# A change to a kernel

A Trainium2 kernel in Tile. Each change is traced through the code before it is run; then its result is given, and at the end why.

## The inputs

The reference program's inputs, by name, type and shape:

~~~text
x: float32 [8, 64, 512]
ctx_1024: float32 [8, 1601, 512]
mask_1x1xSxS2_ik0: int32 [1, 1, 64, 1601]
L0_xattn_Wq: float32 [512, 512]
L0_xattn_bq: float32 [512]
L0_xattn_Wk: float32 [512, 512]
L0_xattn_bk: float32 [512]
L0_xattn_Wv: float32 [512, 512]
L0_xattn_bv: float32 [512]
L0_xattn_Wo: float32 [512, 512]
L0_xattn_bo: float32 [512]
L0_attn_norm_w: float32 [512]
L0_attn_norm_b: float32 [512]
L0_attn_fast_in_w: float32 [2048, 512]
L0_attn_fast_conv_w: float32 [1024, 4]
L0_attn_fast_conv_b: float32 [1024]
L0_attn_fast_x_w: float32 [96, 1024]
L0_attn_fast_dtp_w: float32 [1024, 64]
L0_attn_fast_dtp_b: float32 [1024]
L0_attn_fast_A_log: float32 [1024, 16]
L0_attn_fast_D: float32 [1024]
L0_attn_fast_mout_w: float32 [512, 1024]
L0_attn_slow_in_w: float32 [2048, 512]
L0_attn_slow_conv_w: float32 [1024, 4]
L0_attn_slow_conv_b: float32 [1024]
L0_attn_slow_x_w: float32 [96, 1024]
L0_attn_slow_dtp_w: float32 [1024, 64]
L0_attn_slow_dtp_b: float32 [1024]
L0_attn_slow_A_log: float32 [1024, 16]
L0_attn_slow_D: float32 [1024]
L0_attn_slow_mout_w: float32 [512, 1024]
L0_attn_track_weights: float32 [2]
L0_attn_proj_w: float32 [512, 512]
L0_attn_proj_b: float32 [512]
L0_ffn_Wr: float32 [512, 8]
L0_ffn_br: float32 [8]
L0_ffn_W1: float32 [8, 512, 2048]
L0_ffn_b1: float32 [8, 2048]
L0_ffn_g1: float32 [8, 2048]
L0_ffn_be1: float32 [8, 2048]
L0_ffn_W2: float32 [8, 2048, 512]
L0_ffn_b2: float32 [8, 512]
L0_ffn_g2: float32 [8, 512]
L0_ffn_be2: float32 [8, 512]
~~~

## The kernel

This version passes the check below. Parts that the changes do not touch are left out, as marked.

~~~python
import math
from contextlib import ExitStack
import concourse.bass as bass
import concourse.tile as tile
from concourse import mybir
from concourse.ap import dram_disjoint_views
from concourse.masks import make_identity, make_upper_triangular
from concourse._compat import with_exitstack
F32 = mybir.dt.float32
I32 = mybir.dt.int32
AF = mybir.ActivationFunctionType
ALU = mybir.AluOpType
AX = mybir.AxisListType
PSUM = bass.MemoryType.PSUM
P = 128
B, S, D = 8, 64, 512
T = B * S
NT = T // P
ND = D // P
SK = 1601
H, HD = 16, 32
WIN = SK // 4
DI, NS, R = 1024, 16, 64
NCH = DI // P
DCONV = 4
# ... lines 26 to 32 stand in the diff
_COLS = {}
_n = 0
for _name, _w in (
    [("bq", ND), ("bk", ND), ("bv", ND), ("nw", ND), ("nb", ND)]
    + [(f"{k}{t}", w) for t in range(2) for k, w in (("cw", NCH * DCONV), ("cb", NCH), ("dtb", NCH), ("D", NCH), ("Al", NCH * NS))]
# ... lines 38 to 42 left out
def perceiver_block(ctx: ExitStack, tc: tile.TileContext, a: dict, out: bass.AP):
    nc = tc.nc
    keep = tc.keep_in_program_order
    const = ctx.enter_context(tc.tile_pool(name="const", bufs=1))
    small = ctx.enter_context(tc.tile_pool(name="small", bufs=2))
    xr = const.tile([P, NT, D], F32, name="xr")
    vec = const.tile([P, NVEC], F32, name="vec")
    nc.gpsimd.dma_start(vec, a["vec"])
    ident = const.tile([P, P], F32, name="ident")
    make_identity(nc, ident)
    eps = const.tile([P, 1], F32, name="eps")
    nc.gpsimd.memset(eps, EPS)
    one = const.tile([P, 1], F32, name="one")
    nc.gpsimd.memset(one, 1.0)
    mean_f = const.tile([P, P], F32, name="mean_f")
# ... lines 58 to 61 left out
    def rstd_of(var, n):
        std = small.tile([P, n], F32, tag=f"std{n}", name="std")
        nc.scalar.activation(std, var, AF.Sqrt, bias=eps)
        rs = small.tile([P, n], F32, tag=f"rs{n}", name="rs")
        nc.vector.reciprocal(rs, std)
        return rs
    def layernorm_chunk(dst, src):
        st = small.tile([P, 6], F32, tag="lcst", name="lcst")
        mv = small.tile([P, 2], F32, tag="lcmv", name="lcmv")
        nc.vector.bn_stats(st, src)
        nc.vector.bn_aggr(mv, st)
        rs = small.tile([P, 1], F32, tag="lcrs", name="lcrs")
        nc.scalar.activation(rs, mv[:, 1:2], AF.Ln, bias=eps)
        nc.scalar.activation(rs, rs, AF.Exp, scale=-0.5)
# ... lines 76 to 78 left out
        nc.vector.tensor_tensor(r2, rs, rs, ALU.mult)
        nc.vector.tensor_scalar(r2, r2, var, 1.5, ALU.mult, ALU.add)
        nc.vector.tensor_tensor(rs, rs, r2, ALU.mult)
        nc.vector.tensor_scalar(dst, src, mv[:, 0:1], rs, ALU.subtract, ALU.mult)
    def layernorm(dst, src):
        st = small.tile([P, NT, 6], F32, tag="lnst", name="lnst")
        mv = small.tile([P, NT, 2], F32, tag="lnmv", name="lnmv")
        for c in range(NT):
            nc.vector.bn_stats(st[:, c, :], src[:, c, :])
            nc.vector.bn_aggr(mv[:, c, :], st[:, c, :])
        rs = rstd_of(mv[:, :, 1], NT)
        for c in range(NT):
            nc.vector.tensor_scalar(
                dst[:, c, :], src[:, c, :], mv[:, c, 0:1], rs[:, c : c + 1], ALU.subtract, ALU.mult
            )
    def transposed(pool, dst, src, tag="mm"):
        for m in range(ND):
            tp = pool.tile([P, NT, P], F32, tag=tag, name="tp")
            for c in range(NT):
                nc.tensor.transpose(tp[:, c, :], src[:, c, m * P : (m + 1) * P], ident)
            nc.vector.tensor_copy(dst[m], tp.rearrange("p c x -> p (c x)"))
    def combined_tables():
        keep(nc.scalar.preload_act_table_set("natural_log_exp_and_others"))
    tw = const.tile([P, 2], F32, name="tw")
    an = const.tile([P, 2, NCH * NS], F32, name="an")
    def track_constants():
        nc.gpsimd.dma_start(tw, a["tw"].partition_broadcast(P))
# ... lines 106 to 108 left out
        nc.scalar.activation(tw, tw, AF.Exp, bias=twm, accum_out=tws)
        twr = small.tile([P, 1], F32, tag="twr", name="twr")
        nc.vector.reciprocal(twr, tws)
        nc.vector.tensor_scalar(tw, tw, twr, None, ALU.mult)
        for t in range(2):
# ... lines 114 to 119 stand in the diff
        mask = pool.tile([P, half], I32, name="mask")
        ends = pool.tile([P, 2, half], F32, name="ends")
        far = pool.tile([P, 2], F32, name="far")
        wide_x = a["x"].rearrange("(c p) d -> p c d", p=P)
        for h in range(2):
            rows = slice(h * S, (h + 1) * S)
            o = h * (SK - half)
            keep(nc.sync.dma_start(mask[rows, :], a["mask"][:, o : o + half]))
            nc.gpsimd.iota(
                ends[rows, 0, :], [[1, half]], base=o + 1, channel_multiplier=0, allow_small_or_imprecise_dtypes=True
            )
        for c in range(NT):
            keep(nc.sync.dma_start(xr[:, c, :], wide_x[:, c, :]))
        nc.gpsimd.tensor_scalar(ends[:, 1, :], ends[:, 0, :], -1.0, float(SK + 1), ALU.mult, ALU.add)
# ... lines 134 to 139 left out
        keep(nc.sync.dma_start(wq, a["wq"].rearrange("(k p) e -> p k e", p=P)))
        fp = psum.tile([P, 2, P], F32, tag="tp", name="fp")
        for i in range(2):
            nc.tensor.matmul(fp[:1, i, :], far[:, i : i + 1], ident, start=True, stop=True)
        most = pool.tile([1, 2], F32, name="wmost")
        nc.vector.tensor_reduce(most, fp[:1], AX.X, ALU.max)
# ... lines 146 to 150 left out
        nc.vector.tensor_scalar(res[:, 0:1], most[:, 1:2], -1.0, big + SK, ALU.mult, ALU.add)
        nc.vector.tensor_scalar(res[:, 0:1], res[:, 0:1], float(SK - WIN), None, ALU.min)
        nc.vector.tensor_tensor(most[:, 0:1], most[:, 0:1], res[:, 0:1], ALU.subtract)
        nc.vector.tensor_scalar(most[:, 0:1], most[:, 0:1], big + WIN, None, ALU.is_gt)
        nc.vector.tensor_tensor(res[:, 1:2], res[:, 1:2], most[:, 0:1], ALU.max)
        nc.vector.tensor_copy(found, res)
        return nc.values_load(
            found[0:1, 0:1],
            engines=[mybir.EngineType.SP],
            min_val=0,
# ... lines 161 to 166 stand in the diff
        SBLK = [(o, min(512, W - o)) for o in range(0, W, 512)]
        with ExitStack() as ctx:
            dram = ctx.enter_context(tc.tile_pool(name="dram", bufs=1, space=bass.MemoryType.DRAM))
# ... lines 170 to 176 stand in the diff
            xs, xws, dtws, xdbs, bcs = [None, None], {}, {}, {}, {}
            mbr = None
            pinned = [False]
            def later(dma):
                if pinned[0]:
                    keep(dma)
            def weights(name, src):
                w = mbr.tile([P, 2 * D], F32, tag="w", bufs=4, name=name)
# ... lines 185 to 190 left out
            def in_product(ip, iw, u, o=0, n=T):
                for k in range(ND):
                    nc.tensor.matmul(
                        ip, iw[:, k, u * P : (u + 1) * P], oT[k][:, o : o + n], start=(k == 0), stop=(k == ND - 1)
# ... lines 195 to 201 left out
            def convolved(t, c, ip, o=0, n=T, begun=False):
                x, ip = (v.rearrange("p (b s) -> p b s", s=S) for v in (xs[t][c][:, o : o + n], ip))
                w = c * DCONV + DCONV - 1
                if not begun:
                    keep(nc.vector.tensor_scalar(x, ip, col(f"cw{t}", w), col(f"cb{t}", c), ALU.mult, ALU.add))
                for d in range(1, DCONV):
                    keep(
# ... lines 209 to 229 left out
            with tc.tile_pool(name="at1", bufs=1) as at1, tc.tile_pool(name="at2", bufs=2) as at2, tc.tile_pool(
                name="pa", bufs=2, space=PSUM
            ) as pa:
# ... lines 233 to 244 left out
                def in_window(v):
                    return v if general else v[:, bass.ds(first, W)]
                if not general:
                    first = window(at1, pa, wq)
                z0 = at1.tile([P, ROWS * D // P // 16], F32, name="z0")
                nc.gpsimd.memset(z0, 0.0)
                def clear(e):
                    for rows in (x_rows, y_rows):
                        flat = rows[e * ROWS : (e + 1) * ROWS, :].rearrange("r d -> (r d)").rearrange("(p u x) -> p u x", p=P, u=16)
                        src = z0.rearrange("p (u x) -> p u x", u=1).to_broadcast([P, 16, ROWS * D // P // 16])
                        keep((nc.scalar if general else nc.sync).dma_start(flat, src))
                def load_ctx(b):
                    tiles = []
                    for k in range(ND):
                        t = at3.tile([P, W], F32, tag="ctx", bufs=6 if general else 6 * ND, name=f"ctx_{b}_{k}")
                        dma = nc.sync.dma_start(t, in_window(a["ctx"][b, k * P : (k + 1) * P, :]))
                        if not general:
                            keep(dma)
                        tiles.append(t)
                    return tiles
                ctxs = [] if general else [load_ctx(0)]
                onec = at1.tile([P, 2 * HD], F32, name="onec")
                nc.gpsimd.memset(onec, 1.0)
                madd = at1.tile([P, W], F32, name="madd")
                rsc = at1.tile([P, 1], F32, name="rsc")
                mint = at2.tile([P, W], I32, tag="sc", bufs=4, name="mint")
                for hh in range(2):
                    keep(nc.sync.dma_start(mint[hh * S : (hh + 1) * S, :], in_window(a["mask"])))
# ... lines 273 to 275 left out
                nc.vector.tensor_scalar(madd, madd, -1.0, -NEG * math.sqrt(HD), ALU.add, ALU.mult)
                qbds = [at1.tile([P, ND, 2 * S], F32, name=f"qbd{i}") for i in range(2)]
                for q in qbds:
                    nc.gpsimd.memset(q, 0.0)
# ... lines 280 to 286 stand in the diff
                    layernorm_chunk(xn[:, c, :], xr[:, c, :])
                transposed(pa, xnT, xn, tag="tp")
                for ec in range(ND):
                    qp = pa.tile([P, T], F32, tag="mm", bufs=3, name="qp")
# ... lines 291 to 294 left out
                nc.gpsimd.dma_start(bo, a["bo"].partition_broadcast(P))
                for c in range(NT):
                    nc.gpsimd.tensor_tensor(xr[:, c, :], xr[:, c, :], bo, ALU.add)
                wo = at1.tile([P, ND, D], F32, tag="wqo" if general else "wo", name="wo")
                keep(nc.sync.dma_start(wo, a["wo"].rearrange("(k p) e -> p k e", p=P)))
                if not general:
                    ctxs += [load_ctx(b) for b in range(1, B)]
                    for e in range(E):
                        clear(e)
                def query(b):
                    for r in range(4):
                        rows = slice(r * HD, (r + 1) * HD)
                        hh = r % 2
                        nc.gpsimd.tensor_copy(qbds[b % 2][rows, :, hh * S : (hh + 1) * S], qT[rows, :, b * S : (b + 1) * S])
                def project_k(b, ctx_t, kts):
                    for ec in range(ND):
                        kt = at1.tile([P, W], F32, tag="kt", bufs=5 if general else 8, name=f"kt_{b}_{ec}")
                        kts.append(kt)
                        for o, n in SBLK:
                            kp = pa.tile([P, 512], F32, tag="mm", bufs=3, name="kp")
# ... lines 315 to 324 left out
                def project_v(b, ctx_t, vts):
                    for j in range(KC):
                        n = min(P, W - j * P)
                        vt = vtile(f"vt_{b}_{j}")
                        vts.append(vt)
                        vp = pa.tile([P, D], F32, tag="mm", bufs=3, name="vp")
# ... lines 331 to 340 left out
                    ap_ = pa.tile([P, D], F32, tag="mm", bufs=3, name="ap")
# ... lines 342 to 348 left out
                def normed(c, l1):
                    tp = pa.tile([P, ND, P], F32, tag="tp", name="tpl")
# ... lines 351 to 356 left out
                def scores(b, ec, kts, beside):
# ... lines 358 to 361 left out
                    for i, (o, n) in enumerate(SBLK):
                        sps = pa.tile([P, 2, 512], F32, tag="sp", bufs=1, name="sp")
                        for g in range(2):
                            r0 = g * 2 * HD
# ... lines 366 to 394 left out
                def values(b, ec, vts, scs, rsms):
                    op = pa.tile([P, 2, P], F32, tag="op", bufs=1, name="op")
                    ats, dgs = [], []
                    for g in range(2):
                        at = at2.tile([P, KC, P], F32, tag="at", name="at")
                        for j0 in range(0, KC, 4):
                            js = range(j0, min(j0 + 4, KC))
                            tp = pa.tile([P, 4, P], F32, tag="tp", name="atp")
# ... lines 403 to 405 left out
                            full = [j for j in js if W - j * P >= P]
                            if full:
                                eng = nc.scalar.copy if j0 == 4 else nc.vector.tensor_copy
# ... lines 409 to 431 left out
                    for r in range(4):
                        rows = slice(r * HD, (r + 1) * HD)
# ... lines 434 to 436 left out
                REST = W % P
                VR = 2 * HD // 2
                def rest_v(g):
# ... lines 440 to 444 left out
                    vp = pa.tile([P, D], F32, tag="mm", bufs=3, name="vpr")
                    for k in range(ND):
                        nc.tensor.matmul(vp, rest[:, k, :], wv[:, k, :], start=(k == 0), stop=(k == ND - 1))
                    vt = at1.tile([P, D], F32, tag="vr", bufs=2, name="vr")
                    nc.scalar.copy(vt, vp)
                    return vt
                def narrow_v(b, vts, vrs):
                    for j in range(KC - 1):
                        vt = vtile(f"vt_{b}_{j}")
                        vts.append(vt)
                        vp = pa.tile([P, D], F32, tag="mm", bufs=3, name="vp")
# ... lines 456 to 464 left out
                def narrow_scores(b, ec, kts):
                    scs = []
                    sps = pa.tile([P, 2, 512], F32, tag="sp", bufs=1, name="sp")
                    for g in range(2):
                        r0 = g * 2 * HD
# ... lines 470 to 485 left out
                def narrow_values(b, ec, vts, vr, scs, beside):
                    r0 = b % 4 * VR
                    op = pa.tile([P, P], F32, tag="op", bufs=1, name="op")
                    ats = []
                    for g in range(2):
                        at = at2.tile([P, KC, P], F32, tag="at", name="at")
                        tp = pa.tile([P, KC, P], F32, tag="tp", name="atp")
# ... lines 493 to 501 left out
                    for j in range(KC):
                        rows = slice(0, P) if j < KC - 1 else slice(r0, r0 + REST)
# ... lines 504 to 513 left out
                    for r in range(4):
                        rows = slice(r * HD, (r + 1) * HD)
# ... lines 516 to 518 left out
                def narrow():
# ... lines 520 to 525 left out
                    for b in range(B):
                        last = b == B - 1
# ... lines 528 to 568 left out
                            ip = pa.tile([P, 512], F32, tag="mm", bufs=3, name="ipe")
# ... lines 570 to 579 left out
                for b in range(B if general else 0):
                    last = b == B - 1
# ... lines 582 to 592 left out
                    for ec in range(ND):
# ... lines 594 to 600 left out
                        if b > 0 and b % 2 == 0:
                            if ec == 1:
                                l1 = out_product(b // 2 - 1)
                            elif ec == 2:
# ... lines 605 to 611 left out
                    if last:
# ... lines 613 to 617 left out
                for q in range(2):
                    ip = pa.tile([P, 4, P], F32, tag="mm", bufs=3, name="ipl")
# ... lines 620 to 622 left out
                def begin(c):
                    w = c * DCONV + DCONV - 1
                    keep(nc.scalar.activation(
# ... lines 626 to 629 left out
                for c in range(NCH):
                    convolved(0, c, ips[c], LATE, P, begun=True)
                    if c + 2 < NCH:
                        begin(c + 2)
                    keep(nc.scalar.activation(xs[0][c], xs[0][c], AF.Silu))
                    x_product(xd, 0, c)
# ... lines 636 to 652 stand in the diff
            ) as pm:
                xs[1] = [mb1.tile([P, T], F32, name=f"x1_{c}") for c in range(NCH)]
                pb = mb1.tile([P, D], F32, tag="e", name="pb")
                nc.gpsimd.dma_start(pb, a["proj_b"].partition_broadcast(P))
                for c in range(NT):
                    nc.gpsimd.tensor_tensor(xr[:, c, :], xr[:, c, :], pb, ALU.add)
# ... lines 659 to 663 left out
                def bank(name):
                    return pm.tile([P, T], F32, tag="mm", name=name)
                def load_bc(t, n):
                    bcd, tiles = bcs[t]
                    tiles[n] = mb1.tile([P, 2, 2, T], F32, tag="bc", bufs=NS // 2 + 1, name=f"bc{t}_{n}")
                    nc.sync.dma_start(
                        tiles[n].rearrange("p o n t -> p o (n t)"),
                        bcd[:, n : n + 2, :].rearrange("o n t -> o (n t)").partition_broadcast(P),
# ... lines 672 to 676 left out
                def dt_act(t, c, dp):
                    e = mb1.tile([P, T], F32, tag="e", name="e")
                    keep(nc.scalar.activation(e, dp, AF.Abs, bias=col(f"dtb{t}", c)))
                    r = mb1.tile([P, T], F32, tag="r", name="r")
                    keep(nc.scalar.activation(r, dp, AF.Relu, bias=col(f"dtb{t}", c)))
                    return e, r
                def dt_log(e):
                    keep(nc.scalar.activation(e, e, AF.Exp, scale=-1.0))
                    lu = mb1.tile([P, T], F32, tag="lu", name="lu")
                    keep(nc.scalar.activation(lu, e, AF.Ln, bias=one))
# ... lines 687 to 709 left out
                def beside(t, c):
# ... lines 711 to 785 left out
                    else:
                        parts = [(0, c // 2, c % 2)] + ([(1, c - 4, 0)] if c >= 4 else [])
# ... lines 788 to 810 left out
                for t in range(2):
                    for c in range(NCH):
# ... lines 813 to 816 left out
                        yp = None
                        for n in range(0, NS, 2):
# ... lines 819 to 839 left out
                            keep(nc.vector.tensor_tensor(hc, hs, bc[:, 1], ALU.mult))
                            if due is not None:
                                due()
                                due = None
                            if n == 0:
                                yp = pm.tile([P, T], F32, tag="yp", name="yp")
                                nc.tensor.matmul(yp, dgd, xs[t][c], start=True, stop=False)
                            for j in range(2):
                                nc.tensor.matmul(yp, ident, hc[:, j, :], start=False, stop=(n + j == NS - 1))
                            for job in jobs[n // 2]:
                                job()
                        def due(t=t, c=c, yp=yp):
                            keep(nc.vector.tensor_tensor(xs[t][c], yp, zs[c % 2], ALU.mult))
# ... lines 853 to 855 left out
                for m in range(ND):
                    if m == ND - 1:
                        mos.append(weights("mo", a["slow_mout_w"][:, m * P : (m + 1) * P]))
                    cp = cps[m // 2][:, m % 2, :]
                    for i in range(4, NCH):
                        nc.tensor.matmul(cp, mos[m][:, i, :], xs[1][i], start=(i == 4), stop=(i == NCH - 1))
                    nc.vector.scalar_tensor_tensor(comb[m], cp, tw[:, 1:2], comb[m], ALU.mult, ALU.add)
                pws = [mb1.tile([P, D], F32, name=f"pw{k}", tag=("r", "lu", "u1", "pw")[k]) for k in range(ND)]
                for k in range(ND):
                    nc.sync.dma_start(pws[k], a["proj_w"][k * P : (k + 1) * P, :])
                for c in range(NT):
                    pp = pm.tile([P, D], F32, tag=("mm", "yp")[c % 2], name="pp")
                    for k in range(ND):
                        nc.tensor.matmul(pp, comb[k][:, c * P : (c + 1) * P], pws[k], start=(k == 0), stop=(k == ND - 1))
                    nc.vector.tensor_tensor(xr[:, c, :], xr[:, c, :], pp, ALU.add)
            mbx.close()
            with ExitStack() as moe:
# ... lines 873 to 886 stand in the diff
                    if p == 0:
                        return v[0]
                    d = v[bass.ds(turn[p], 1)]
                    return d.rearrange("o x -> (o x)") if len(v.shape) == 2 else d.rearrange("o x y -> (o x) y")
                def load_w1(p):
                    ws = []
                    for k in range(ND):
                        w = mo1.tile([P, F], F32, tag="w1", bufs=8, name=f"w1_{p}_{k}")
                        nc.sync.dma_start(w, of_turn(a["w1"][:, k * P : (k + 1) * P, :], p))
                        ws.append(w)
                    return ws
                def load_w2(p):
                    ws = []
                    for q in range(NQ):
                        w = mo1.tile([P, 4, D], F32, tag="w2", bufs=6, name=f"w2_{p}_{q}")
                        nc.sync.dma_start(
                            w, of_turn(a["w2"][:, q * D : (q + 1) * D, :], p).rearrange("(k p) f -> p k f", p=P)
# ... lines 904 to 907 left out
                xgT0 = mo1.tile([P, ND, CAP], F32, name="xgT0")
                with tc.tile_pool(name="mor", bufs=1) as mor:
                    xT = mor.tile([P, NT, D], F32, name="xT")
                    pr = mor.tile([P, NT, E], F32, name="pr")
                    for c in range(NT):
                        st = small.tile([P, 6], F32, tag="lnst1", name="lnst1")
                        nc.vector.bn_stats(st, xr[:, c, :])
                        mv = small.tile([P, 2], F32, tag="lnmv1", name="lnmv1")
                        nc.vector.bn_aggr(mv, st)
                        rs = rstd_of(mv[:, 1:2], 1)
                        nc.vector.tensor_scalar(l3[:, c, :], xr[:, c, :], mv[:, 0:1], rs, ALU.subtract, ALU.mult)
                        tp = pe.tile([P, D], F32, tag="tp", name="tp3")
                        for k in range(ND):
                            nc.tensor.transpose(tp[:, k * P : (k + 1) * P], l3[:, c, k * P : (k + 1) * P], ident)
                        nc.vector.tensor_copy(xT[:, c, :], tp)
                        rp = pe.tile([P, E], F32, tag="yp", name="rp")
# ... lines 924 to 932 left out
                    def tiny(name):
                        return mor.tile([P, NT], F32, name=name)
                    def wide(name, n=NT):
                        return mor.tile([P, n, E], F32, name=name)
                    left = wide("left")
                    hots, tops = [], []
                    for i in range(2):
# ... lines 940 to 945 left out
                        first = tiny(f"first{i}")
# ... lines 947 to 958 left out
                    rank = pe.tile([P, NT + 1, E], F32, tag="mm", name="rank")
                    nc.tensor.matmul(rank[:, :NT, :], before, chose, start=True, stop=False)
                    nc.tensor.matmul(rank[:, :NT, :], ones, upto[:, :NT, :], start=False, stop=True)
                    count = pe.tile([P, E], F32, tag="mm", name="count")
# ... lines 963 to 968 left out
                    for c in range(NT):
                        nc.vector.tensor_scalar(take[:, c, :], iota, place0[:, c : c + 1], None, ALU.is_equal)
                    for k in range(ND):
                        gp = pe.tile([P, CAP], F32, tag=("tp", "yp")[k % 2], name="gp")
# ... lines 973 to 977 left out
                    key = mor.tile([P, E], F32, name="key")
                    nc.vector.scalar_tensor_tensor(key, count, float(E), iota[:, :E], ALU.mult, ALU.subtract)
                    others = E - 1
                    more = mor.tile([P, others, others], F32, name="more")
                    nc.vector.tensor_tensor(
# ... lines 983 to 985 left out
                        ALU.is_gt,
                    )
                    pos = mor.tile([P, E], F32, name="pos")
                    nc.vector.memset(pos[:, 0:1], 0.0)
                    nc.vector.tensor_reduce(pos[:, 1:], more, AX.X, ALU.add)
                    nc.vector.tensor_scalar(pos[:, 1:], pos[:, 1:], 1.0, None, ALU.add)
                    at_turn = mor.tile([1, E, E], F32, name="at_turn")
                    nc.vector.tensor_tensor(
                        at_turn,
                        pos[:1].rearrange("p (o e) -> p o e", o=1).to_broadcast([1, E, E]),
                        iota[:1, :E].rearrange("p (e o) -> p e o", o=1).to_broadcast([1, E, E]),
                        ALU.is_equal,
                    )
                    nc.vector.tensor_tensor(
                        at_turn, at_turn, iota[:1, :E].rearrange("p (o e) -> p o e", o=1).to_broadcast([1, E, E]), ALU.mult
                    )
                    order_f = mor.tile([1, E], F32, name="order_f")
                    nc.vector.tensor_reduce(order_f, at_turn, AX.X, ALU.add)
                    nc.vector.tensor_copy(order, order_f)
# ... lines 1005 to 1012 stand in the diff
                        at_row = wide(f"at_row{i}")
                        nc.vector.tensor_tensor(at_row, hots[i], row, ALU.mult)
                        slot_f = tiny(f"slot_f{i}")
                        nc.vector.tensor_reduce(slot_f, at_row, AX.X, ALU.add)
                        nc.vector.tensor_copy(slots[i], slot_f)
                    for c in range(NT):
                        for i in range(2):
                            nc.gpsimd.indirect_dma_start(
                                x_parts[c * 2 + i],
                                bass.IndirectOffsetOnAxis(ap=slots[i][:, c : c + 1], axis=0),
                                l3[:, c, :],
                                None,
                            )
                    most_f = mor.tile([P, 1], F32, name="most_f")
                    nc.vector.tensor_tensor(room, count, room, ALU.subtract)
# ... lines 1028 to 1033 stand in the diff
                    ls = tiny("ls")
                    nc.vector.tensor_reduce(ls, ex, AX.X, ALU.add)
                    nc.vector.reciprocal(ls, ls)
                    nc.vector.tensor_tensor(ex, ex, over_e(ls), ALU.mult)
                    den = tiny("den")
                    final = mor.tile([P, E], F32, name="final")
                    nc.vector.tensor_scalar(final, pos, float(E - 1), None, ALU.is_equal)
                    its = wide("its")
                    for i in range(2):
                        pick = wide(f"pick{i}")
                        nc.vector.tensor_tensor(pick, ex, hots[i], ALU.mult)
# ... lines 1045 to 1051 stand in the diff
                        nc.vector.tensor_tensor(gone, past, hots[i], ALU.mult)
                        nc.vector.tensor_reduce(over[i], gone, AX.X, ALU.add)
                        nc.vector.tensor_tensor(over[i], over[i], gates[i], ALU.mult)
                        mine = share if i == 0 else tiny("mine")
                        nc.vector.tensor_tensor(its, hots[i], over_c(final), ALU.mult)
                        nc.vector.tensor_reduce(mine, its, AX.X, ALU.add)
                        nc.vector.tensor_tensor(mine, mine, gates[i], ALU.mult)
                    nc.vector.tensor_tensor(share, share, mine, ALU.add)
                    place7 = tiny("place7")
# ... lines 1061 to 1063 left out
                    for c in range(NT):
                        give = mor.tile([P, P], F32, tag="give", bufs=2, name="give")
                        nc.vector.tensor_scalar(
                            give, iota[:, :P], place7[:, c : c + 1], share[:, c : c + 1], ALU.is_equal, ALU.mult
                        )
                        gp = pe.tile([P, P], F32, tag=("tp", "yp")[c % 2], name="gp7")
                        nc.tensor.transpose(gp, give, ident)
                        nc.scalar.copy(put[:, c * P : (c + 1) * P], gp)
                for p in range(1, E):
                    turn[p] = nc.values_load(
                        order[0:1, p : p + 1],
                        engines=[mybir.EngineType.SP, mybir.EngineType.Pool],
                        min_val=0,
                        max_val=E - 1,
                        skip_runtime_bounds_check_because="an expert's number, or a sum of none",
                    )
                mo2 = moe.enter_context(tc.tile_pool(name="mo2", bufs=2))
                NQ = NF // 4
                def fetch(p, s0, n):
                    xg = mo2.tile([P, 2, D], F32, tag="xg", name="xg")
                    for u, (o, m) in enumerate(parts(n)):
                        r0 = p * ROWS + s0 + o
                        nc.gpsimd.dma_start(xg[:m, u, :], x_rows[r0 : r0 + m, :])
                    xgT = mo2.tile([P, ND, CAP], F32, tag="xgT", name="xgT")
                    for k in range(0, ND, 2):
                        tp = pe.tile([P, 2, CAP], F32, tag="yp", name="xtp")
# ... lines 1090 to 1109 left out
                def up(hf, st):
# ... lines 1111 to 1114 left out
                    for i in range(hf * NF // 2, (hf + 1) * NF // 2):
                        hp = pe.tile([P, CAP], F32, tag="mm", name="hp")[:, :n]
                        for k in range(ND):
                            nc.tensor.matmul(
                                hp,
                                st["w1"][k][:, i * P : (i + 1) * P],
# ... lines 1121 to 1125 left out
                    summed("mean", st, hf, h[:, hf * 8 : hf * 8 + 8, :])
                def center(hf, st):
                    n = st["n"]
                    h = st["h"][:, hf * 8 : hf * 8 + 8, :]
                    nc.vector.tensor_tensor(h, h, over_f(st["mean"], n), ALU.subtract)
                    sq = mo1.tile([P, 8, CAP], F32, tag="sq", name="sq")[:, :, :n]
                    nc.scalar.activation(sq, h, AF.Square)
                    summed("var", st, hf, sq)
                def scale(hf, st):
                    n = st["n"]
                    h = st["h"][:, hf * 8 : hf * 8 + 8, :]
                    if hf == 0:
                        st["rs"] = mo1.tile([P, CAP], F32, tag="rs", name="rsf")
                        nc.scalar.activation(st["rs"][:, :n], st["var"][:, :n], AF.Sqrt, bias=eps)
                        nc.vector.reciprocal(st["rs"][:, :n], st["rs"][:, :n])
                    nc.vector.tensor_tensor(h, h, over_f(st["rs"], n), ALU.mult)
                    for i in range(8):
                        f = NF + hf * 8 + i
                        nc.scalar.activation(
                            h[:, i, :],
                            h[:, i, :],
                            AF.Identity,
# ... lines 1148 to 1154 stand in the diff
                        yp = pe.tile([P, CAP], F32, tag="yp", name="yp2")[:, :n]
                        for i in range(NF):
                            nc.tensor.matmul(
                                yp,
                                ws[i // 4][:, i % 4, m * P : (m + 1) * P],
                                st["h"][:, i, :],
                                start=(i == 0),
# ... lines 1162 to 1171 stand in the diff
                            nc.tensor.transpose(tp[:m, k * P : (k + 1) * P], yT[:, k, o : o + m], ident)
                        bs = small.tile([P, 6], F32, tag="bs", name="bs")
                        nc.vector.bn_stats(bs[:m], tp[:m])
                        mv = small.tile([P, 2], F32, tag="mv", name="mv")
                        nc.vector.bn_aggr(mv[:m], bs[:m])
# ... lines 1177 to 1212 stand in the diff
                            nc.gpsimd.dma_start(st["ev"], of_turn(a["ev"], p))
                            st["xgT"] = xgT0 if mine else fetch(p, s0, n)
# ... lines 1215 to 1244 stand in the diff
    from concourse.bass_utils import run_bass_kernel_spmd
    i = {k: np.asarray(v) for k, v in inputs.items()}
    A, X, FF = "L0_attn_", "L0_xattn_", "L0_ffn_"
    def cols(v, n):
        v = v.reshape(n, P, -1)
        return v.transpose(1, 0, 2).reshape(P, -1)
    parts = [cols(i[X + "bq"], ND), cols(i[X + "bk"], ND), cols(i[X + "bv"], ND), cols(i[A + "norm_w"], ND), cols(i[A + "norm_b"], ND)]
    for tr in ("fast_", "slow_"):
        for k in ("conv_w", "conv_b", "dtp_b", "D", "A_log"):
            parts.append(cols(i[A + tr + k], NCH))
    arrays = {
        "x": i["x"].reshape(T, D),
        "ctx": i["ctx_1024"].transpose(0, 2, 1),
        "mask": i["mask_1x1xSxS2_ik0"].reshape(S, SK),
        "vec": np.concatenate(parts, axis=1),
        "rows": np.stack([i[FF + "g2"], i[FF + "be2"]], axis=1).reshape(E, 2 * D),
        "ev": np.concatenate(
            [i[FF + k].reshape(E, n, P).transpose(0, 2, 1) for k, n in (("b1", NF), ("g1", NF), ("be1", NF), ("b2", ND))], axis=2
# ... lines 1263 to 1271 left out
        "wr": i[FF + "Wr"],
        "br": i[FF + "br"],
        "w1": i[FF + "W1"],
# ... lines 1275 to 1290 left out
~~~

## The check

Each version is built for the chip and then run in the instruction-level simulator with its race detector on. The run must end, and the outputs must be finite and agree with the reference within bounds. A version can fail by a data race, a semaphore race, a deadlock, NaN or inf, wrong values, a read of memory that it has not written, or a refusal by the build. The simulator fills memory that was never written with NaN and refuses most reads of bytes that still belong to an earlier tile. Tile gives a tile its slot at its first write; tiles of one tag take their slots in the order in which the code first writes them, while other ready work may be reordered; a deadlock over slots is found when the kernel is built.

## Change 1, to the kernel above

~~~diff
--- before.py
+++ after.py
@@ -26,7 +26,7 @@
 E, F = 8, 2048
 NF = F // P
 CAP = 192
-FULL = 5
+SLOTS = (CAP, CAP, CAP, 176, 160, P, P, P)
 ROWS = -(-T // CAP) * CAP
 EPS = 1e-5
 NEG = -1e10
@@ -114,6 +114,7 @@
             nc.scalar.activation(an[:, t, :], col(f"Al{t}", 0, NCH * NS), AF.Exp)
             nc.vector.tensor_scalar(an[:, t, :], an[:, t, :], -1.0, None, ALU.mult)
     found = const.tile([1, 2], I32, name="found")
+    either = const.tile([1, 1], I32, name="either")
     def window(pool, psum, wq):
         half = SK // 2 + 1
         big = 8192.0
@@ -161,6 +162,21 @@
             max_val=SK - WIN,
             skip_runtime_bounds_check_because="the least of itself and this",
         )
+    oT_all = const.tile([P, ND, T], F32, name="oT")
+    wr = const.tile([P, ND, E], F32, name="wr")
+    br = const.tile([P, E], F32, name="br")
+    iota = const.tile([P, CAP], F32, name="iota")
+    before = const.tile([P, P], F32, name="before")
+    ones = const.tile([P, P], F32, name="ones")
+    over = [const.tile([P, NT], F32, name=f"over{i}") for i in range(2)]
+    slots = [const.tile([P, NT], I32, name=f"slot{i}") for i in range(2)]
+    most = const.tile([P, 1], I32, name="most")
+    def what_the_router_needs():
+        nc.gpsimd.dma_start(wr, a["wr"].rearrange("(k p) e -> p k e", p=P))
+        nc.gpsimd.dma_start(br, a["br"].partition_broadcast(P))
+        nc.gpsimd.iota(iota, [[1, CAP]], channel_multiplier=0, allow_small_or_imprecise_dtypes=True)
+        make_upper_triangular(nc, before, 1.0, diag=False)
+        nc.gpsimd.memset(ones, 1.0)
     def block(general):
         W = SK if general else WIN
         KC = (W + P - 1) // P
@@ -170,7 +186,6 @@
             x_rows = dram.tile([E * ROWS, D], F32, name="x_rows")
             y_rows = dram.tile([E * ROWS, D], F32, name="y_rows")
             x_parts = dram_disjoint_views(x_rows, 2 * NT)
-            oT_all = const.tile([P, ND, T], F32, name="oT")
             oT = [oT_all[:, k, :] for k in range(ND)]
             TR = ("fast", "slow")
             mbx = ExitStack()
@@ -280,7 +295,7 @@
                 qT = at1.tile([P, ND, T], F32, name="qT")
                 xn = oT_all
                 def vtile(name):
-                    return at1.tile([P, D], F32, tag="vt", bufs=KC + 4, name=name)
+                    return at1.tile([P, D], F32, tag="vt", bufs=KC + (3 if general else 4), name=name)
                 xnT = [vtile(f"xnT{k}") for k in range(ND)]
                 combined_tables()
                 for c in range(NT):
@@ -636,17 +651,8 @@
                 x_done(0, xd)
                 combined_tables()
                 cx.close()
-            late = ctx.enter_context(tc.tile_pool(name="late", bufs=1))
-            wr = late.tile([P, ND, E], F32, name="wr")
-            nc.gpsimd.dma_start(wr, a["wr"].rearrange("(k p) e -> p k e", p=P))
-            br = late.tile([P, E], F32, name="br")
-            nc.gpsimd.dma_start(br, a["br"].partition_broadcast(P))
-            iota = late.tile([P, CAP], F32, name="iota")
-            nc.gpsimd.iota(iota, [[1, CAP]], channel_multiplier=0, allow_small_or_imprecise_dtypes=True)
-            before = late.tile([P, P], F32, name="before")
-            make_upper_triangular(nc, before, 1.0, diag=False)
-            ones = late.tile([P, P], F32, name="ones")
-            nc.gpsimd.memset(ones, 1.0)
+            if not general:
+                what_the_router_needs()
             l3 = oT_all.rearrange("p k t -> p (k t)").rearrange("p (c d) -> p c d", c=NT)
             with tc.tile_pool(name="mb1", bufs=1) as mb1, tc.tile_pool(name="mb2", bufs=2) as mb2, tc.tile_pool(
                 name="pm", bufs=1, space=PSUM
@@ -873,14 +879,10 @@
                 mo1 = moe.enter_context(tc.tile_pool(name="mo1", bufs=1))
                 pe = moe.enter_context(tc.tile_pool(name="pe", bufs=2, space=PSUM))
                 gates = [mo1.tile([P, NT], F32, name=f"gate{i}") for i in range(2)]
-                over = [mo1.tile([P, NT], F32, name=f"over{i}") for i in range(2)]
-                slots = [mo1.tile([P, NT], I32, name=f"slot{i}") for i in range(2)]
-                most = mo1.tile([P, 1], I32, name="most")
                 put = mo1.tile([P, T], F32, name="put")
+                share = mo1.tile([P, NT], F32, name="share")
                 order = mo1.tile([1, E], I32, name="order")
                 turn = {}
-                def slots_of(p):
-                    return CAP if p < FULL else P
                 def parts(n):
                     return [(o, min(P, n - o)) for o in range(0, n, P)]
                 def of_turn(v, p):
@@ -1005,8 +1007,12 @@
                     row = wide("row")
                     nc.vector.scalar_tensor_tensor(row, over_c(pos), float(ROWS), rank[:, :NT, :], ALU.mult, ALU.add)
                     room = mor.tile([P, E], F32, name="room")
-                    nc.vector.tensor_scalar(room, pos, FULL - 0.5, float(P - CAP), ALU.is_gt, ALU.mult)
-                    nc.vector.tensor_scalar(room, room, float(CAP), None, ALU.add)
+                    less = mor.tile([P, E], F32, name="less")
+                    nc.vector.memset(room, float(SLOTS[0]))
+                    for p in range(1, E):
+                        if SLOTS[p] < SLOTS[p - 1]:
+                            nc.vector.tensor_scalar(less, pos, p - 0.5, float(SLOTS[p] - SLOTS[p - 1]), ALU.is_gt, ALU.mult)
+                            nc.vector.tensor_tensor(room, room, less, ALU.add)
                     past = wide("past")
                     nc.vector.tensor_tensor(past, rank[:, :NT, :], over_c(room), ALU.is_ge)
                     for i in range(2):
@@ -1028,6 +1034,10 @@
                     nc.vector.tensor_reduce(most_f, room, AX.X, ALU.max)
                     nc.vector.tensor_scalar(most_f, most_f, 0.0, None, ALU.max)
                     nc.vector.tensor_copy(most, most_f)
+                    rare = mor.tile([1, 1], F32, name="rare")
+                    nc.vector.tensor_copy(rare, found[:, 1:2])
+                    nc.vector.tensor_tensor(rare, rare, most_f[:1], ALU.max)
+                    nc.vector.tensor_copy(either, rare)
                     ex = wide("ex")
                     nc.vector.tensor_tensor(ex, pr, over_e(tops[0]), ALU.subtract)
                     nc.scalar.activation(ex, ex, AF.Exp)
@@ -1045,7 +1055,6 @@
                         nc.vector.tensor_reduce(gates[i], pick, AX.X, ALU.add)
                     nc.vector.tensor_tensor(den, gates[0], gates[1], ALU.add)
                     nc.vector.reciprocal(den, den)
-                    share = tiny("share")
                     for i in range(2):
                         nc.vector.tensor_tensor(gates[i], gates[i], den, ALU.mult)
                         gone = wide(f"gone{i}")
@@ -1148,7 +1157,11 @@
                             bias=st["ev"][:, NF + f : NF + f + 1],
                             scale=st["ev"][:, f : f + 1],
                         )
-                def down(p, s0, st):
+                def load_rows(p):
+                    rows = mo1.tile([P, 2, D], F32, tag="rows", bufs=2, name="rows")
+                    nc.gpsimd.dma_start(rows.rearrange("p r d -> p (r d)"), of_turn(a["rows"], p).partition_broadcast(P))
+                    return rows
+                def down(p, s0, st, between=None):
                     ws, n = st["w2"], st["n"]
                     yT = mo2.tile([P, ND, CAP], F32, tag="yT", bufs=1, name="yT")
                     for m in range(ND):
@@ -1162,10 +1175,10 @@
                                 stop=(i == NF - 1),
                             )
                         nc.scalar.activation(yT[:, m, :n], yp, AF.Relu, bias=st["ev"][:, 3 * NF + m : 3 * NF + m + 1])
-                    rows = mo1.tile([P, 2, D], F32, tag="rows", name="rows")
-                    nc.gpsimd.dma_start(rows.rearrange("p r d -> p (r d)"), of_turn(a["rows"], p).partition_broadcast(P))
+                        if between is not None:
+                            between(m)
                     last = p == E - 1 and s0 == 0
-                    eng = nc.vector if last else nc.gpsimd
+                    rows = st["rows"] if last else load_rows(p)
                     for o, m in parts(n):
                         tp = pe.tile([P, D], F32, tag="tp", name="ytp")
                         for k in range(ND):
@@ -1177,36 +1190,55 @@
                         std = small.tile([P, 1], F32, tag="std1", name="std")
                         nc.scalar.activation(std[:m], mv[:m, 1:2], AF.Sqrt, bias=eps[:m])
                         rs = small.tile([P, 1], F32, tag="rs1", name="rs")
+                        y = mo2.tile([P, D], F32, tag="y", name="ye")
+                        if last:
+                            nc.vector.scalar_tensor_tensor(y, tp, mv[:, 0:1], rows[:, 0, :], ALU.subtract, ALU.mult)
+                            nc.vector.reciprocal(rs, std)
+                            nc.vector.tensor_scalar(put, put, rs, None, ALU.mult)
+                            continue
                         nc.vector.reciprocal(rs[:m], std[:m])
-                        y = mo2.tile([P, D], F32, tag="y", name="ye")
                         nc.vector.tensor_scalar(y[:m], tp[:m], mv[:m, 0:1], rs[:m], ALU.subtract, ALU.mult)
-                        eng.tensor_tensor(y[:m], y[:m], rows[:m, 0, :], ALU.mult)
-                        eng.tensor_tensor(y[:m], y[:m], rows[:m, 1, :], ALU.add)
-                        if not last:
-                            r0 = p * ROWS + s0 + o
-                            nc.gpsimd.dma_start(y_rows[r0 : r0 + m, :], y[:m])
-                    if last:
-                        for c in range(NT):
-                            cp = pe.tile([P, D], F32, tag=("yp", "mm")[c % 2], name="cp7")
-                            nc.tensor.matmul(cp, put[:, c * P : (c + 1) * P], y, start=True, stop=True)
-                            nc.vector.tensor_tensor(xr[:, c, :], xr[:, c, :], cp, ALU.add)
-                def collect(shares):
+                        nc.gpsimd.tensor_tensor(y[:m], y[:m], rows[:m, 0, :], ALU.mult)
+                        nc.gpsimd.tensor_tensor(y[:m], y[:m], rows[:m, 1, :], ALU.add)
+                        r0 = p * ROWS + s0 + o
+                        nc.gpsimd.dma_start(y_rows[r0 : r0 + m, :], y[:m])
+                    return y
+                def store(c):
+                    keep(nc.sync.dma_start(out[c * P : (c + 1) * P, :], xr[:, c, :]))
+                def ended(prev):
+                    assert parts(prev[2]["n"]) == [(0, P)]
+                    rows = prev[2]["rows"]
                     for c in range(NT):
-                        y = mo2.tile([P, 2, D], F32, tag="xg", name="yb")
-                        for i in range(2):
-                            nc.gpsimd.indirect_dma_start(
-                                y[:, i, :], None, y_rows, bass.IndirectOffsetOnAxis(ap=slots[i][:, c : c + 1], axis=0)
-                            )
-                            nc.vector.scalar_tensor_tensor(
-                                xr[:, c, :], y[:, i, :], shares[i][:, c : c + 1], xr[:, c, :], ALU.mult, ALU.add
-                            )
+                        keep(nc.vector.scalar_tensor_tensor(
+                            xr[:, c, :], rows[:, 1, :], share[:, c : c + 1], xr[:, c, :], ALU.mult, ALU.add
+                        ))
+                    ys = [gathered(c) for c in range(NT)]
+                    y7 = down(*prev)
+                    for c in range(NT):
+                        cp = pe.tile([P, D], F32, tag=("yp", "mm")[c % 2], name="cp7")
+                        nc.tensor.matmul(cp, put[:, c * P : (c + 1) * P], y7, start=True, stop=True)
+                        keep(nc.vector.tensor_tensor(xr[:, c, :], xr[:, c, :], cp, ALU.add))
+                        added(c, ys[c], gates)
+                        store(c)
+                def gathered(c):
+                    y = mo2.tile([P, 2, D], F32, tag="xg", name="yb") if c % 2 else mo1.tile([P, 2, D], F32, tag="w1", bufs=8, name="yb")
+                    for i in range(2):
+                        nc.gpsimd.indirect_dma_start(
+                            y[:, i, :], None, y_rows, bass.IndirectOffsetOnAxis(ap=slots[i][:, c : c + 1], axis=0)
+                        )
+                    return y
+                def added(c, y, shares):
+                    for i in range(2):
+                        keep(nc.vector.scalar_tensor_tensor(
+                            xr[:, c, :], y[:, i, :], shares[i][:, c : c + 1], xr[:, c, :], ALU.mult, ALU.add
+                        ))
                 def experts(todo):
                     first = todo[0] == (0, 0)
                     prev = None
                     for p, s0 in todo + [(E, 0)]:
                         st = {}
                         if p < E:
-                            st["n"] = n = slots_of(p) if s0 == 0 else CAP
+                            st["n"] = n = SLOTS[p] if s0 == 0 else CAP
                             mine = (p, s0) == (0, 0)
                             st["w1"] = first_w1 if mine else load_w1(p)
                             st["ev"] = mo1.tile([P, 3 * NF + ND], F32, tag="ev", bufs=3, name="ev")
@@ -1215,30 +1247,44 @@
                         for hf in range(2):
                             if p < E:
                                 up(hf, st)
-                            if prev is not None:
+                            if prev is not None and not (p == E and first and hf == 0):
                                 for i in range(2):
                                     (center, scale)[hf](i, prev[2])
                         if prev is not None:
                             prev[2]["w2"] = load_w2(prev[0])
                             if p == E and first:
-                                collect(gates)
-                            down(*prev)
+                                ended(prev)
+                            elif p == E - 1 and first:
+                                st["rows"] = load_rows(p)
+                                def between(m):
+                                    if m == 1:
+                                        for i in range(2):
+                                            center(i, st)
+                                down(*prev, between)
+                            else:
+                                down(*prev)
                         prev = (p, s0, st)
                 experts([(p, 0) for p in range(E)])
-                full = nc.values_load(
-                    most[0:1, 0:1], min_val=0, max_val=T, skip_runtime_bounds_check_because="a count of T tokens"
+            def flag(tile, most):
+                return nc.values_load(
+                    tile, min_val=0, max_val=most, skip_runtime_bounds_check_because="a count, or a comparison"
                 )
-                with tc.If(full > 0):
-                    experts([(p, s0) for p in range(E) for s0 in range(slots_of(p), T, CAP)])
-                    collect(over)
-        for c in range(NT):
-            nc.sync.dma_start(out[c * P : (c + 1) * P, :], xr[:, c, :])
+            rare = flag(most[0:1, 0:1] if general else either[0:1, 0:1], T)
+            with tc.If(rare > 0):
+                with ExitStack() as inner:
+                    if not general:
+                        inner.enter_context(tc.If(flag(most[0:1, 0:1], T) > 0))
+                    mo1 = inner.enter_context(tc.tile_pool(name="mo1r", bufs=1))
+                    pe = inner.enter_context(tc.tile_pool(name="per", bufs=2, space=PSUM))
+                    mo2 = inner.enter_context(tc.tile_pool(name="mo2r", bufs=2))
+                    experts([(p, s0) for p in range(E) for s0 in range(SLOTS[p], T, CAP)])
+                    for c in range(NT):
+                        added(c, gathered(c), over)
+                        store(c)
+                if not general:
+                    with tc.If(flag(found[0:1, 1:2], 1) > 0):
+                        block(True)
     block(False)
-    outside = nc.values_load(
-        found[0:1, 1:2], min_val=0, max_val=1, skip_runtime_bounds_check_because="the result of a comparison"
-    )
-    with tc.If(outside > 0):
-        block(True)
 def kernel(**inputs):
     import numpy as np
     import concourse.bacc as bacc
~~~

### Trace

1. The hunks in order.
- `FULL` becomes `SLOTS = (192,192,192,176,160,128,128,128)`.
- New `either` [1,1] I32 in `const`.
- `oT_all`, `wr`, `br`, `iota`, `before`, `ones`, `over`, `slots` and `most` move to `const`, shared by both calls of `block`.
- Tag `vt` has `KC + 3` slots in the general block, 16 instead of 17.
- Pool `late` goes; `what_the_router_needs()` runs only when `not general`.
- `share` moves to `mo1`; `slots_of` goes.
- `room` is built from `SLOTS` through `less`.
- `rare` and `either` take the maximum of `found[:, 1:2]` and `most_f[:1]`.
- `load_rows` uses tag `rows`, 2 slots; `down` gains `between`; the last expert folds `rs` into `put`.
- New `store`, `ended`, `gathered` (tags `xg` and `w1`) and `added`.
- `experts` moves `center` of expert 7 into `down` of expert 6.
- The overflow path leaves the `moe` stack, opens `mo1r`, `per` and `mo2r`, and `block(True)` nests under `tc.If(rare > 0)`.

2. Does `room` equal `SLOTS[pos]`? It starts at 192. The loop adds -16 for pos > 2.5, -16 for pos > 3.5 and -32 for pos > 4.5, giving 192, 192, 192, 176, 160, 128, 128, 128. These match. An expert whose count exceeds its room raises `most` and goes through the overflow path, so smaller rooms change the route and not the sum.

3. Do overflow trips stay inside `ROWS`? `ROWS` = ceil(512/192)·192 = 576. For p = 3, s0 is 176 and 368, ending at 560. For p = 4, s0 is 160 and 352, ending at 544. For p = 0 the end is 576, and for p = 5 it is 512. All cover 512 and none pass 576. `parts(176)` gives (0,128),(128,48), and `parts(160)` gives (0,128),(128,32). Each starts at partition 0.

4. Is the last expert's arithmetic kept? The old term was put·((tp − mean)·rs·g + b). Now `y` = (tp − mean)·`rows[:, 0, :]`, and `put` is scaled by `rs`. `put` is the transpose of `give`, so its partitions are slot rows, the same axis as `rs`. The bias term is `rows[:, 1, :]` times `share`, which is per token and nonzero only for tokens of the final expert. A token of that expert with rank 128 or more gets the bias here although `give` has no column for it; the overflow path would add the bias again. That needs the expert in last turn to hold over 128 tokens. The turns among experts 1 to 7 are ordered by falling count, so the smallest of seven holds at most 1024/7 = 146. The case needs a nearly flat routing and is only possible. The `place7` lines are left out. The new `scalar_tensor_tensor` has one PSUM input, `tp`, on VectorE, which is legal.

5. Is each `center` run once? At p = 7, `up(0)` and `up(1)` run with `center` and `scale` of expert 6. Then `down(6)` calls `between(1)`, which centres expert 7 after both halves of its mean exist. At p = 8 with `first`, hf = 0 is skipped and hf = 1 scales. In the overflow call `first` is false, since `todo[0]` is (0, 192), and the old order holds. The body of `summed` is left out, so the tag of `var` is unseen. Expert 6's `var` was last read in `scale`, before `down(6)`, so a single slot is already free. `between` allocates `sq`, whose earlier readers are also done.

6. Tag `rows`, 2 slots: does the early load of rows 7 block? At p = 7, `load_rows(7)` takes one slot, which needs rows 4 released. Then `load_rows(6)` inside `down` needs rows 5 released, and its readers are GpSimd ops of `down(5)`. Rows 7 lives until `down(7)`, which loads nothing because `last` is true. Two are live at most, which fits.

7. `gathered` in `ended`: is there a slot cycle? Chunks 0 and 2 use tag `w1` with 8 slots. Expert 6's four tiles and expert 7's four are read by `up`, all earlier in the code. Chunks 1 and 3 use `xg` with 2 slots, last held by `fetch(6)` and `fetch(7)`, and both are read by then. All four `yb` tiles are live until `added`, two per tag. [P,2,D] F32 is 4 KiB against the 8 KiB `w1` slot, so there is no growth. In the overflow path `gathered` finds the rebound `mo1` and `mo2`, because the names are variables of `block` read at call time.

8. Are the gathered bytes written? `y_rows` is cleared by `clear(e)`, and rows for turns 0 to 6 are stored by `down` earlier in the code. Tokens of expert 7 or past their room read cleared zeros. The Trainium skill, "DMA: Bandwidth & Descriptors", states that a shared queue does not order two DMAs. The order here comes from Tile's tracking of the `y_rows` tile, written under that name before the gathers.

9. The two writes of `out`. `store(c)` runs in `ended` and, on a rare path, again for the same rows. `keep` gives issue order only, and `out` is not a pool tile. An `If` body is scheduled as a discrete unit. Also, the second `store(c)` reads `xr[:, c, :]` after `added` writes it, and that write waits for the first `store(c)` to finish reading `xr`. That wait is on the first DMA's completion, which orders the pair. In `block(True)`, `xr` is rewritten before its stores; the reload lines are left out.

10. Who writes the moved names? `wr`, `br`, `iota`, `before` and `ones` are written in `block(False)`, before the router and before any nested general block. `over`, `slots` and `most` are written in the router and read inside the `If` after `moe` closes, which is why they need `const`. `found` is written in `window`. `rare` copies I32 to F32 on partition 0, and `most_f[:1]` is on partition 0 too. The name `rare` is later rebound to a register value, and `flag`'s parameter `tile` only shadows locally.

11. Space. The moved tiles add 128 + 32 + 768 + 512 + 512 bytes plus five small tiles, about 2 KiB per partition during attention. The general block gives back one 2 KiB `vt` slot, and `oT_all` is no longer allocated twice. With KC = 13, 16 slots hold 13 value tiles and three of the next batch; the consuming lines are left out. `rows` grows by 4 KiB in `mo1`, while `late` shrinks by most of what `const` gained. The total cannot be formed. `per` opens after `pe` closes and is closed by `inner` before `block(True)`, so PSUM is not doubled.

12. Weighing. No printed line gives a certain fault. The possible ones, by order of meeting, are: a build refusal over SBUF space or the three-deep `If` nesting; a slot cycle on `vt` with 16 slots; and a double bias for an overflowing last expert. The riskiest new access is the early gather from `y_rows` into `w1` and `xg` slots. It is closed by `down(*prev, between)` storing turn 6 earlier in the code and by both tags' earlier tiles being fully read. The forecast is a pass.

Verdict before the run: it passes the check (chance of passing: 69 in 100).

### Result

The version passed the check.

## Why change 1 passed

A near version deadlocked:

~~~text
DeadlockException: Deadlock detected!
Tile slot0_20674 (needed by I-12413, BassTileConditionalBlock from kernel.py::1283) is waiting for a slot of tag 'slot0' (without tag= or offset=, a tile's tag is its name) of pool 'const' (bufs=1); all of that tag's slots are held by slot0_5059.
If the tiles on a line above must be live at the same time, raise bufs= for their tag or give some of them another tag.
  line 1331, in kernel: with tile.TileContext(nc) as tc:
~~~

From that version to this one (the hunks that bear on the fault; one other is left out):

~~~diff
--- before.py
+++ after.py
@@ -163,4 +163,19 @@
             skip_runtime_bounds_check_because="the least of itself and this",
         )
+    oT_all = const.tile([P, ND, T], F32, name="oT")
+    wr = const.tile([P, ND, E], F32, name="wr")
+    br = const.tile([P, E], F32, name="br")
+    iota = const.tile([P, CAP], F32, name="iota")
+    before = const.tile([P, P], F32, name="before")
+    ones = const.tile([P, P], F32, name="ones")
+    over = [const.tile([P, NT], F32, name=f"over{i}") for i in range(2)]
+    slots = [const.tile([P, NT], I32, name=f"slot{i}") for i in range(2)]
+    most = const.tile([P, 1], I32, name="most")
+    def what_the_router_needs():
+        nc.gpsimd.dma_start(wr, a["wr"].rearrange("(k p) e -> p k e", p=P))
+        nc.gpsimd.dma_start(br, a["br"].partition_broadcast(P))
+        nc.gpsimd.iota(iota, [[1, CAP]], channel_multiplier=0, allow_small_or_imprecise_dtypes=True)
+        make_upper_triangular(nc, before, 1.0, diag=False)
+        nc.gpsimd.memset(ones, 1.0)
     def block(general):
         W = SK if general else WIN
@@ -638,15 +652,6 @@
                 combined_tables()
                 cx.close()
-            late = const
-            wr = late.tile([P, ND, E], F32, name="wr")
-            nc.gpsimd.dma_start(wr, a["wr"].rearrange("(k p) e -> p k e", p=P))
-            br = late.tile([P, E], F32, name="br")
-            nc.gpsimd.dma_start(br, a["br"].partition_broadcast(P))
-            iota = late.tile([P, CAP], F32, name="iota")
-            nc.gpsimd.iota(iota, [[1, CAP]], channel_multiplier=0, allow_small_or_imprecise_dtypes=True)
-            before = late.tile([P, P], F32, name="before")
-            make_upper_triangular(nc, before, 1.0, diag=False)
-            ones = late.tile([P, P], F32, name="ones")
-            nc.gpsimd.memset(ones, 1.0)
+            if not general:
+                what_the_router_needs()
             l3 = oT_all.rearrange("p k t -> p (k t)").rearrange("p (c d) -> p c d", c=NT)
             with tc.tile_pool(name="mb1", bufs=1) as mb1, tc.tile_pool(name="mb2", bufs=2) as mb2, tc.tile_pool(
@@ -875,7 +880,4 @@
                 pe = moe.enter_context(tc.tile_pool(name="pe", bufs=2, space=PSUM))
                 gates = [mo1.tile([P, NT], F32, name=f"gate{i}") for i in range(2)]
-                over = [late.tile([P, NT], F32, name=f"over{i}") for i in range(2)]
-                slots = [late.tile([P, NT], I32, name=f"slot{i}") for i in range(2)]
-                most = late.tile([P, 1], I32, name="most")
                 put = mo1.tile([P, T], F32, name="put")
                 share = mo1.tile([P, NT], F32, name="share")
~~~

The weak place is the nested `block(True)`, which now runs inside `tc.If(rare > 0)`, while that conditional block still reads the first call's `slots` in `gathered` and `over` in `added`.

In the near version `late = const`, and each call of `block` ran `late.tile([P, NT], I32, name=f"slot{i}")`. The message states the rule: without `tag=` a tile's tag is its name, and pool `const` has `bufs=1`. So the second call's `slot0_20674`, needed by the conditional block I-12413, waited for the one slot of tag `slot0`, held by `slot0_5059`. The holder is the first call's tile, since each of the two calls makes one `slot0`. By the hunk headers, line 1283 is the inner `with tc.If(flag(found[0:1, 1:2], 1) > 0):` around `block(True)`. The first tile is read beside it, inside the same outer `tc.If(rare > 0)`. A tile's release depends on all its accessors, and Tile schedules the outer block as a unit, so the release cannot come before the nested call. In the original kernel `slots` was a tile of `mo1`, a pool closed before `block(True)`.

The passing version makes `slots`, `over` and `most` once, above `def block(general)`. The general call rewrites the same tiles and asks for no second slot. `oT_all`, `wr`, `br`, `iota`, `before` and `ones` get the same treatment, and `if not general: what_the_router_needs()` fills the router constants once, before the nested call reads them. Whether those other names alone would deadlock is not run. The pass settles nothing about the chip.

The trace in hindsight. The forecast was right, but no step tied the single creation of `slots` to the one-slot tag under the nested call. Step 10 came closest, giving only lifetime past `moe` as the reason; step 12 named the early gather as riskiest.

Step 4's "the overflow path would add the bias again" stays open. The gathered `y_rows` row does carry `rows[:m, 1, :]`, and no printed line cuts `share` by `room`, but the left-out lines after `place7` are unseen. The pass does not show that this case was run.

The result settles SBUF space, the `If` nesting and the 16 `vt` slots for the build. Steps 5, 9 and 11 also rested on left-out lines.

Steps 1 and 11 misread `oT_all`. It was already a tile of `const`, and under one name with `bufs=1` its two `tile()` calls shared one slot, so "no longer allocated twice" frees no space.

To carry over. When a function that creates named tiles (without `tag=`, `offset=` or their own `bufs=`) in a `bufs=1` SBUF pool opened outside it, as `const` is here, has written them ahead of a conditional block and is called again from inside that block, check whether that block still reads the first call's tiles of the same name; both then need the one slot of that tag.
